# A change to a kernel

A Trainium2 kernel in Tile for eight cores. Each change is traced through the code before it is run; then its result is given, and at the end why.

## The inputs

From the reference program:

~~~python
kernel_name = 'mk_cond_resid_d1_seqx_r2_696c7f'
~~~

The reference program's inputs, by name, type and shape, before any split over the cores:

~~~text
x: bfloat16 [4, 1024, 512]
cond_256: bfloat16 [4, 128]
L0_cond_Wq: bfloat16 [512, 512]
L0_cond_Wk: bfloat16 [512, 512]
L0_cond_Wv: bfloat16 [512, 512]
L0_cond_Wo: bfloat16 [512, 512]
L0_cond_g1w: bfloat16 [512, 128]
L0_cond_g1b: bfloat16 [512]
L0_cond_b1w: bfloat16 [512, 128]
L0_cond_b1b: bfloat16 [512]
L0_cond_g2w: bfloat16 [512, 128]
L0_cond_g2b: bfloat16 [512]
L0_cond_b2w: bfloat16 [512, 128]
L0_cond_b2b: bfloat16 [512]
L0_cond_gate_w: bfloat16 [2048, 512]
L0_cond_hid_w: bfloat16 [2048, 512]
L0_cond_out_w: bfloat16 [512, 2048]
~~~

## The kernel

This version passes the check below.

~~~python
from contextlib import ExitStack
from itertools import chain
import concourse.bass as bass
from concourse import mybir
from concourse.libnrt import (
    PhysicalAddress,
    get_dma_mask_from_physical,
    logical_to_physical_core_id,
)
from concourse.masks import make_identity
from concourse.kernels.custom_comms.operand import DstId, remote_transfer
BF = mybir.dt.bfloat16
F32 = mybir.dt.float32
ALU = mybir.AluOpType
ACTF = mybir.ActivationFunctionType
ET = mybir.EngineType
P = 128
SC = 32.0 ** -0.5
EPS = 1e-6
SLOTS = (0, 1, 4, 5, 2, 3, 6, 7)
def input_shard_spec():
    eight = ("core_a", "core_b", "hbm")
    return {
        "x": (("core_a", "core_b"), None, None),
        "cond_256": (("core_a", "core_b"), None),
        "L0_cond_Wq": ("hbm", None),
        "L0_cond_Wk": ("hbm", None),
        "L0_cond_Wv": ("hbm", None),
        "L0_cond_gate_w": (eight, None),
        "L0_cond_hid_w": (eight, None),
        "L0_cond_out_w": (None, eight),
    }
def phys(arm, rank):
    base = arm.logical - arm.logical % 8
    return logical_to_physical_core_id(base + rank, arm.node_id_4, trn_type="TRN2")
def route(arm, rank):
    dst = phys(arm, rank)
    return PhysicalAddress.from_phys(dst, node_id=arm.node_id_4), get_dma_mask_from_physical(arm.pa.phys, dst)
def kernel(tc, ins, outs):
    nc = tc.nc
    W = {k[len("L0_cond_"):]: v for k, v in ins.items() if k.startswith("L0_cond_")}
    x, cond = ins["x"], ins["cond_256"]
    orow = outs[0][:, :, :].rearrange("b (h q) d -> (b h) q d", h=2)
    with ExitStack() as stack:
        stack.enter_context(tc.manual_schedule(engines={ET.PE, ET.Activation, ET.DVE, ET.Pool}))
        cp = stack.enter_context(tc.sbuf_pool(name="const", bufs=1))
        wp = stack.enter_context(tc.sbuf_pool(name="work", bufs=2))
        early_ctx = tc.sbuf_pool(name="early", bufs=1)
        ep = early_ctx.__enter__()
        pre_ctx = tc.psum_pool(name="pre", bufs=7)
        pp = pre_ctx.__enter__()
        every = cp.tile([P, 8, 3072], BF, name="every")
        PIECES = [(0, 2, 0, 512), (2, 1, 0, 512), (3, 1, 0, 256), (3, 1, 256, 512)]
        gats = {pc: cp.tile([P, 8, pc[1], pc[3] - pc[2]], BF, name=f"gat{i}") for i, pc in enumerate(PIECES)}
        ofull = [cp.tile([P, 2, 2, 256], BF, name=f"ofull{b}") for b in range(2)]
        mine = ep.tile([P, 3072], BF, name="mine")
        xs = ep.tile([P, 8, 512], BF, name="xs")
        gw = cp.tile([P, 4, 4, P], BF, name="gw")
        gb = cp.tile([P, 4, 4], BF, name="gb")
        tcol = cp.tile([P, 1], BF, name="tcol")
        wq = ep.tile([P, 2, 512], BF, name="wq")
        wk = ep.tile([P, 2, 512], BF, name="wk")
        wv = ep.tile([P, 2, 512], BF, name="wv")
        wg = ep.tile([P, 2, 512], BF, name="wg")
        wh = ep.tile([P, 2, 512], BF, name="wh")
        wd = ep.tile([P, 4, 256], BF, name="wd")
        wo = cp.tile([P, 4, 512], BF, name="wo")
        xo = cp.tile([P, 4, 512], BF, name="xo")
        ld = nc.sync.dma_start
        def xload(a):
            ld(out=xs[:, a:a + 2, :], in_=x[0, a * P:(a + 2) * P, :].rearrange("(t p) d -> p t d", p=P))
        def condload(i, n):
            ld(out=gw[:, i], in_=W[n + "w"].rearrange("(p c) t -> p c t", p=P))
            ld(out=gb[:, i], in_=W[n + "b"].rearrange("(p c) -> p c", p=P))
        def wload(t, n):
            ld(out=t[:], in_=W[n].rearrange("(a p) d -> p a d", p=P))
        xload(0)
        xload(4)
        ld(out=tcol[:], in_=cond[0, :].rearrange("(p o) -> p o", o=1))
        condload(0, "g1")
        condload(1, "b1")
        wload(wk, "Wk")
        wload(wq, "Wq")
        xload(2)
        xload(6)
        wload(wv, "Wv")
        wload(wg, "gate_w")
        wload(wh, "hid_w")
        wload(wd, "out_w")
        wload(wo, "Wo")
        condload(2, "g2")
        condload(3, "b2")
        pid = nc.sync.partition_id()
        own0 = nc.sync.snap((pid % 2) * 512)
        ld(out=xo[:], in_=x[0, bass.ds(own0, 512), :].rearrange("(t p) d -> p t d", p=P))
        ident = cp.tile([P, P], BF, name="ident")
        nhalf = cp.tile([P, 8], F32, name="nhalf")
        warm = cp.tile([P, 1], F32, name="warm")
        hot = cp.tile([P, 512], BF, name="hot")
        nc.vector.memset(hot[:], 0.0)
        vv = cp.tile([P, 8, 8, 33], BF, name="vv")
        nc.vector.memset(warm[:], 0.0)
        nc.scalar.activation(warm[:], warm[:], ACTF.Exp)
        nc.gpsimd.memset(nhalf[:], -0.5)
        make_identity(nc, ident[:])
        nc.gpsimd.memset(vv[:, :, :, 32:33], 1.0)
        ms = cp.tile([P, 8], F32, name="ms")
        rs = cp.tile([P, 8], F32, name="rs")
        xr = ep.tile([P, 8, 512], BF, name="xr")
        xnT = ep.tile([P, 4, 1024], BF, name="xnT")
        gbv = cp.tile([P, 4, 4], F32, name="gbv")
        gT = [cp.tile([P, 8, P], BF, name=f"gT{i}") for i in range(2)]
        wqT = ep.tile([P, 4, 256], BF, name="wqT")
        wkT = ep.tile([P, 4, 256], BF, name="wkT")
        wvT = ep.tile([P, 4, 256], BF, name="wvT")
        woT = cp.tile([P, 4, 512], BF, name="woT")
        qT = cp.tile([P, 2, 1024], BF, name="qT")
        kT = cp.tile([P, 2, 1024], BF, name="kT")
        def rms(ssq, rstd, n):
            v = wp.tile([P, 8], F32, name="rmsv")
            nc.vector.tensor_scalar(v[:, :n], ssq, 1.0 / 512, EPS, ALU.mult, ALU.add)
            nc.gpsimd.tensor_tensor(rstd, v[:, :n], nhalf[:, :n], ALU.pow)
        def sumsq(a):
            junk = wp.tile([P, 512], BF, name="junk")
            nc.scalar.activation(junk[:], xs[:, a], ACTF.Square, accum_out=ms[:, a:a + 1])
            junk = wp.tile([P, 512], BF, name="junkv")
            nc.vector.tensor_tensor_reduce(junk[:], xs[:, a + 1], xs[:, a + 1], 1.0, 0.0, ALU.mult, ALU.add, ms[:, a + 1:a + 2])
            rms(ms[:, a:a + 2], rs[:, a:a + 2], 2)
        def rescale(a):
            for t in (a, a + 1):
                nc.vector.tensor_scalar(xr[:, t], xs[:, t], rs[:, t:t + 1], None, ALU.mult)
        def copy(eng, dst, src):
            (nc.vector.tensor_copy if eng == "v" else nc.scalar.copy)(dst, src)
        def wtrans_group(pool, tag, dst, src, na, b0, per, eng, stride=False):
            pt = pool.tile([P, per, na * P], BF, name=tag)
            for b in range(per):
                for a in range(na):
                    s = src[:, a, b0 + b::4] if stride else src[:, a, (b0 + b) * P:(b0 + b + 1) * P]
                    nc.tensor.transpose(pt[:, b, a * P:(a + 1) * P], s, ident[:])
            copy(eng, dst[:, b0:b0 + per, :], pt[:])
        def cond_trans(pool, tag, i0, eng):
            pt = pool.tile([P, 8, P], BF, name=tag)
            for i in range(2):
                for c in range(4):
                    nc.tensor.transpose(pt[:, i * 4 + c], gw[:, i0 + i, c], ident[:])
            copy(eng, gT[i0 // 2][:], pt[:])
        def cond_mm(pool, tag, i0):
            pv = pool.tile([P, 8], F32, name=tag)
            for j in range(8):
                nc.tensor.matmul(pv[:, j:j + 1], gT[i0 // 2][:, j], tcol[:], start=j == 0, stop=True, skip_group_check=True)
            nc.vector.tensor_tensor(gbv[:, i0:i0 + 2].rearrange("p i c -> p (i c)"), pv[:],
                                    gb[:, i0:i0 + 2].rearrange("p i c -> p (i c)"), ALU.add)
        def affine(c, hb, src, eng):
            dst = xnT[:, c, hb * 512:(hb + 1) * 512]
            if eng == "a":
                nc.scalar.activation(dst, src, ACTF.Identity, bias=gbv[:, 1, c:c + 1], scale=gbv[:, 0, c:c + 1])
            else:
                nc.vector.tensor_scalar(dst, src, gbv[:, 0, c:c + 1], gbv[:, 1, c:c + 1], ALU.mult, ALU.add)
        def proj_mm(ps, w, quad, tb_, c):
            nc.tensor.matmul(ps[:], w[:, c, quad * P:(quad + 1) * P], xnT[:, c, tb_ * 512:(tb_ + 1) * 512], start=c == 0, stop=c == 3)
        def proj(dst, w, quad, tb_, key):
            ps = psm.tile([P, 512], F32, name="mm")
            for c in range(4):
                proj_mm(ps, w, quad, tb_, c)
            nc.vector.tensor_copy(dst[:, quad, tb_ * 512:(tb_ + 1) * 512], ps[:])
            done.add((key, quad, tb_))
            yield 1060
        def vproj(s):
            ps = psm.tile([P, 2, 256], F32, name="mm")
            for i in range(2):
                for c in range(4):
                    nc.tensor.matmul(ps[:, i], xnT[:, c, (s + i) * P:(s + i + 1) * P], wvT[:, c, :], start=c == 0, stop=c == 3)
            nc.vector.tensor_copy(vv[:, s:s + 2, :, 0:32], ps[:].rearrange("p s (h d) -> p s h d", h=8))
            done.update({("v", s), ("v", s + 1)})
            yield 1060
        def run(g):
            for _ in g:
                pass
        done = set()
        hpt = pp.tile([P, 512], F32, name="heat", bufs=1)
        def heat(n):
            for _ in range(n):
                nc.tensor.matmul(hpt[:], hot[:, 0:P], hot[:], start=True, stop=True)
        heat(10)
        sumsq(0)
        sumsq(4)
        rescale(0)
        rescale(4)
        pts = [pp.tile([P, 512], BF, name="pre") for c in range(4)]
        def xt(hs):
            for c in range(4):
                for s in (2 * hs, 2 * hs + 1):
                    nc.tensor.transpose(pts[c][:, s * P:(s + 1) * P], xr[:, SLOTS[s], c::4], ident[:])
        cond_trans(pp, "pre", 0, "a")
        xt(0)
        wtrans_group(pp, "pre", wkT, wk, 2, 0, 4, "a", True)
        xt(1)
        cond_mm(pp, "pre", 0)
        wtrans_group(pp, "pre", wqT, wq, 2, 0, 4, "a", True)
        for c in range(4):
            affine(c, 0, pts[c][:], "v")
        def sq_act(a):
            junk = wp.tile([P, 512], BF, name="junk")
            nc.scalar.activation(junk[:], xs[:, a], ACTF.Square, accum_out=ms[:, a:a + 1])
        def sq_dve(a):
            junk = wp.tile([P, 512], BF, name="junkv")
            nc.vector.tensor_tensor_reduce(junk[:], xs[:, a], xs[:, a], 1.0, 0.0, ALU.mult, ALU.add, ms[:, a:a + 1])
        sq_act(2)
        sq_act(6)
        sq_act(7)
        sq_dve(3)
        rms(ms[:, 2:4], rs[:, 2:4], 2)
        heat(2)
        psk = pp.tile([P, 512], F32, name="pre")
        for c in range(4):
            proj_mm(psk, wkT, 0, 0, c)
            if c < 3:
                heat(1)
        copy("v", kT[:, 0, 0:512], psk[:])
        psq = pp.tile([P, 512], F32, name="pre")
        for c in range(4):
            proj_mm(psq, wqT, 0, 0, c)
        copy("a", qT[:, 0, 0:512], psq[:])
        rms(ms[:, 6:8], rs[:, 6:8], 2)
        rescale(2)
        wtrans_group(pp, "pre", wvT, wv, 2, 0, 4, "v", True)
        rescale(6)
        heat(2)
        done.update({("k", 0, 0), ("q", 0, 0)})
        for gt in gats.values():
            nc.gpsimd.memzero(gt[:])
        pre_ctx.__exit__(None, None, None)
        pss = stack.enter_context(tc.psum_pool(name="ps_s", bufs=2, reuse_waits="tile"))
        psa = stack.enter_context(tc.psum_pool(name="ps_acc", bufs=2, reuse_waits="tile"))
        psm = stack.enter_context(tc.psum_pool(name="ps_mm", bufs=2, reuse_waits="tile"))
        cc = stack.enter_context(tc.collective(
            replica_groups=[list(range(8))],
            shared_outs=[every[:], ofull[0][:], ofull[1][:]] + [gt[:] for gt in gats.values()], sems=7))
        state = {}
        def filler_a():
            pt = [psm.tile([P, 2, 512], BF, name="mm") for _ in range(2)]
            for hc in range(2):
                for c in (2 * hc, 2 * hc + 1):
                    for s in range(4):
                        nc.tensor.transpose(pt[hc][:, c % 2, s * P:(s + 1) * P], xr[:, SLOTS[4 + s], c::4], ident[:])
                for c in (2 * hc, 2 * hc + 1):
                    affine(c, 1, pt[hc][:, c % 2], "v")
                yield 560
            yield from vproj(0)
            yield from proj(kT, wkT, 0, 1, "k")
            yield from vproj(2)
            mv = mine[:].rearrange("p (w k h) -> p w k h", w=3, k=4)
            for dst, src in ((mv[:, 0], wg), (mv[:, 1], wh)):
                wtrans_group(psm, "mm", dst, src, 2, 0, 4, "v", True)
                yield 560
            wtrans_group(psm, "mm", mine[:, 2048:3072].rearrange("p (k h) -> p k h", k=2), wd, 4, 0, 2, "v")
            yield 560
            done.add("mine")
            state["inc"] = cc.remote_dma_broadcast_einops(every[:], mine[:], remote_sem=cc.sems[0], repeat="R p f -> S p R f")
            yield from vproj(4)
            yield from proj(kT, wkT, 1, 0, "k")
            yield from proj(qT, wqT, 1, 0, "q")
            yield from vproj(6)
            yield from proj(kT, wkT, 1, 1, "k")
            for quad in range(2):
                yield from proj(qT, wqT, quad, 1, "q")
            done.add("early")
            for b0 in (0, 2):
                wtrans_group(psm, "mm", woT, wo, 4, b0, 2, "v")
                yield 560
            cond_trans(psm, "mm", 2, "v")
            yield 560
            cond_mm(psm, "mm", 2)
            yield 100
        ob = [cp.tile([P, 4, 256], BF, name=f"ob{b}") for b in range(2)]
        ms2 = cp.tile([P, 4], F32, name="ms2")
        rs2 = cp.tile([P, 4], F32, name="rs2")
        class Fill:
            def __init__(self):
                self.q = []
                self.debt = 0.0
            def one(self):
                try:
                    return next(self.q[0])
                except StopIteration:
                    self.q.pop(0)
                    return 0
            def step(self, ns):
                self.debt += ns
                while self.q and self.debt > 0:
                    self.debt -= abs(self.one())
                if not self.q:
                    self.debt = 0.0
            def until(self, key):
                while key not in done:
                    self.debt -= self.one()
            def drain(self):
                while self.q:
                    self.one()
        fill = Fill()
        units = [(b, (2 * q, 2 * q + 1), m) for b in range(2) for q in range(2) for m in range(8)]
        Sx, accs = {}, {}
        def emit_qk(u):
            b, ps, m = u
            quad = ps[0] // 2
            fill.until(("q", quad, b))
            fill.until(("k", quad, m // 4))
            S = [pss.tile([P, 2, 512], F32, name="S") for _ in ps]
            for n, p in enumerate(ps):
                for i in range(2):
                    h = 2 * p + i
                    r = slice(32 * (h % 4), 32 * (h % 4) + 32)
                    nc.tensor.matmul(S[n][:, i], kT[r, quad, m * P:(m + 1) * P], qT[r, quad, b * 512:(b + 1) * 512], start=True, stop=True)
            for n, p in enumerate(ps):
                pT = wp.tile([P, 2, 512], BF, name="pT", bufs=8)
                nc.scalar.activation(pT[:], S[n][:], ACTF.Exp, scale=SC)
                Sx[b, p, m] = pT
        def emit_pv(u):
            b, ps, m = u
            fill.until(("v", m))
            for p in ps:
                if m == 0:
                    accs[b, p] = psa.tile([P, 8, 33], F32, name="acc")
                acc = accs[b, p]
                pT = Sx.pop((b, p, m))
                for i in range(2):
                    for t in range(4):
                        k = i * 4 + t
                        nc.tensor.matmul(acc[:, k], pT[:, i, t * P:(t + 1) * P], vv[:, m, 2 * p + i], start=(m == 0 and k == 0), stop=m == 7, skip_group_check=True)
                if m == 7:
                    rec = wp.tile([P, 8], F32, name="rec")
                    nc.vector.reciprocal(rec[:], acc[:, :, 32])
                    dst = ob[b][:, :, p * 64:(p + 1) * 64].rearrange("p t (i d) -> p i t d", i=2)
                    nc.vector.tensor_tensor(
                        dst, acc[:, :, 0:32].rearrange("p (i t) d -> p i t d", i=2),
                        rec[:].rearrange("p (i t) -> p i t", i=2).unsqueeze(3).to_broadcast([P, 2, 4, 32]), ALU.mult)
        def exchange(b):
            for arm in tc.SwitchCoreId([ET.Pool], n=256):
                s = arm.logical % 2
                tr = []
                for d in range(2):
                    pa, mask = route(arm, arm.logical % 8 - s + d)
                    tr.append(remote_transfer(
                        dst_ids=[DstId(rid=pa.rid, pnc=pa.pnc)], dma_engine_mask=mask & (0xFF00 if d else 0xFF),
                        remote_sem=cc.sems[1 + b].sem, src=ob[b][:, 2 * d:2 * d + 2, :], dst=ofull[b][:, s]))
                cc.remote_dma_fused(tr)
        late = {}
        def mlp(b, ghpool, ghname, wide):
            lp = late["lp"]
            x1, xx = late["x1"], late["xx"]
            yield -3500
            cc.wait_inc(cc.sems[1 + b], 16, acquire=[ofull[b][:]])
            oT = lp.tile([P, 4, 256], BF, name="oT")
            pt = psm.tile([P, 4, 256], BF, name="mm")
            for c in range(4):
                for t in range(2):
                    nc.tensor.transpose(pt[:, c, t * P:(t + 1) * P], ofull[b][:, c // 2, t, (c % 2) * P:(c % 2 + 1) * P], ident[:])
            nc.vector.tensor_copy(oT[:], pt[:])
            yield 560
            yield -900
            xr2 = lp.tile([P, 2, 512], BF, name="xr2")
            for t in range(2):
                ps = psm.tile([P, 512], F32, name="mm")
                for c in range(4):
                    nc.tensor.matmul(ps[:], oT[:, c, t * P:(t + 1) * P], woT[:, c, :], start=c == 0, stop=c == 3)
                g = 2 * b + t
                nc.vector.tensor_tensor(x1[:, g], ps[:], xo[:, g], ALU.add)
                junk = lp.tile([P, 512], BF, name="junk2")
                if wide:
                    nc.scalar.activation(junk[:], x1[:, g], ACTF.Square, accum_out=ms2[:, g:g + 1])
                else:
                    nc.vector.tensor_tensor_reduce(junk[:], x1[:, g], x1[:, g], 1.0, 0.0, ALU.mult, ALU.add, ms2[:, g:g + 1])
                yield 1060
            rms(ms2[:, 2 * b:2 * b + 2], rs2[:, 2 * b:2 * b + 2], 2)
            for t in range(2):
                g = 2 * b + t
                nc.gpsimd.tensor_tensor(xx[:, g], x1[:, g], xo[:, g], ALU.add)
            yield -3500
            for t in range(2):
                g = 2 * b + t
                nc.vector.tensor_scalar(xr2[:, t], x1[:, g], rs2[:, g:g + 1], None, ALU.mult)
            x2T = lp.tile([P, 4, 256], BF, name="x2T")
            pt = psm.tile([P, 4, 256], BF, name="mm")
            for c in range(4):
                for t in range(2):
                    nc.tensor.transpose(pt[:, c, t * P:(t + 1) * P], xr2[:, t, c::4], ident[:])
            for c in range(4):
                nc.vector.tensor_scalar(x2T[:, c], pt[:, c], gbv[:, 2, c:c + 1], gbv[:, 3, c:c + 1], ALU.mult, ALU.add)
            yield 560
            yield -900
            h = lp.tile([P, 16, 256], BF, name="h")
            if b == 0:
                cc.wait_inc(cc.sems[0], state["inc"], acquire=[every[:]])
            h0 = 0
            while h0 < 16:
                n = 2 if "attn" in done and h0 % 2 == 0 else 1
                gh = (pss if "attn" in done else psm).tile([P, 2, n, 256], F32, name="S" if "attn" in done else "mm")
                for wi in range(2):
                    for q in range(n):
                        r, o = (h0 + q) // 2, ((h0 + q) % 2) * P
                        for k in range(4):
                            f = wi * 1024 + k * 256 + o
                            nc.tensor.matmul(gh[:, wi, q], every[:, r, f:f + P], x2T[:, k], start=k == 0, stop=k == 3)
                th = lp.tile([P, n, 256], BF, name="th", bufs=3)
                nc.scalar.activation(th[:], gh[:, 0], ACTF.Tanh, scale=0.5)
                t1 = lp.tile([P, n, 256], F32, name="t1", bufs=3)
                nc.vector.scalar_tensor_tensor(t1[:], th[:], 1.0, gh[:, 0], ALU.add, ALU.mult)
                nc.vector.scalar_tensor_tensor(h[:, h0:h0 + n], t1[:], 0.5, gh[:, 1], ALU.mult, ALU.mult)
                h0 += n
                yield 1070 * n
            done.add(("h", b))
            res = lp.tile([P, 2, 512], BF, name="res")
            pieces = [(0, 0, 512), (1, 0, 256), (1, 256, 512)] if wide else [(0, 0, 512), (1, 0, 512)]
            for t, c0, c1 in pieces:
                ps = psm.tile([P, 512], F32, name="mm")
                for hc in range(16):
                    r, o = hc // 2, 2048 + (hc % 2) * 512
                    nc.tensor.matmul(ps[:, c0:c1], h[:, hc, t * P:(t + 1) * P], every[:, r, o + c0:o + c1], start=hc == 0, stop=hc == 15)
                    yield 0.52 * (c1 - c0)
                nc.vector.tensor_tensor(res[:, t, c0:c1], ps[:, c0:c1], xx[:, 2 * b + t, c0:c1], ALU.add)
                if wide:
                    sem = cc.sems[4 + t + (c0 > 0)]
                    send(2 * b + t, 1, c0, c1, res[:, t:t + 1, c0:c1], sem)
                    recv(2 * b + t, 1, c0, c1, sem)
            if not wide:
                send(0, 2, 0, 512, res[:], cc.sems[3])
        stores = []
        def store(dst, src):
            st = nc.sync.dma_start(out=dst, in_=src)
            for other in stores:
                tc.declare_no_dep(st.ins, other.ins, reason="output stores are disjoint")
            stores.append(st)
        def send(g, n, c0, c1, src, sem):
            for arm in tc.SwitchCoreId([ET.Pool], n=256):
                rank = arm.logical % 8
                if rank:
                    pa, mask = route(arm, 0)
                    cc.remote_dma(gats[g, n, c0, c1][:, rank], src, remote_sem=sem, pid=pa.pnc, routing_id=pa.rid, dma_engine_mask=mask)
            store(orow[0, g * P:(g + n) * P, c0:c1].rearrange("(t p) d -> p t d", p=P), src)
        def recv(g, n, c0, c1, sem):
            for arm in tc.SwitchCoreId([ET.Pool], n=256):
                if arm.logical % 8 == 0:
                    tot = sum(bin(get_dma_mask_from_physical(phys(arm, r), arm.pa.phys)).count("1") for r in range(1, 8))
                    cc.wait_inc(sem, tot, acquire=[gats[g, n, c0, c1][:]])
            for t in range(n):
                store(orow[1:8, (g + t) * P:(g + t + 1) * P, c0:c1].rearrange("r p d -> p r d"), gats[g, n, c0, c1][:, 1:8, t])
        def late_recv():
            recv(0, 2, 0, 512, cc.sems[3])
            yield 0
        LAG = 4
        fill.q.append(filler_a())
        nq = npv = 0
        issued = consumed = clock = 0
        for i in range(len(units) + LAG):
            if i < len(units):
                clock += len(units[i][1])
            else:
                clock += 1
            while nq < len(units) and issued + len(units[nq][1]) <= clock + 1:
                u = units[nq]
                if u == (1, (0, 1), 0):
                    fill.until("early")
                    early_ctx.__exit__(None, None, None)
                    late["lp"] = lp = stack.enter_context(tc.sbuf_pool(name="late", bufs=2, reuse_waits="tile"))
                    late["x1"] = lp.tile([P, 4, 512], F32, name="x1", bufs=1)
                    late["xx"] = lp.tile([P, 4, 512], F32, name="xx", bufs=1)
                emit_qk(u)
                nq += 1
                issued += len(u[1])
            while npv < len(units) and consumed + len(units[npv][1]) <= clock - LAG:
                u = units[npv]
                emit_pv(u)
                npv += 1
                consumed += len(u[1])
                if u == (0, (2, 3), 7):
                    exchange(0)
                    fill.q.append(chain(mlp(0, psm, "mm", False), late_recv()))
                if u == units[-1]:
                    exchange(1)
            if i < 31:
                fill.step(1100 if i == 0 else 1350 if i < 8 else 700 if i < 17 else 1000 if i < 21 else 1600)
        while npv < len(units):
            emit_pv(units[npv])
            npv += 1
            if npv == len(units):
                exchange(1)
        done.add("attn")
        last = mlp(1, pss, "S", True)
        pauses = 0
        for ns in last:
            if ns < 0:
                fill.step(-ns)
                pauses += 1
            if pauses == 4:
                fill.drain()
        fill.drain()
~~~

## The check

Each version is built for the chip and then run in the instruction-level simulator with its race detector on. The run must end, and the outputs must be finite and agree with the reference within bounds. A version can fail by a data race, a semaphore race, a deadlock, NaN or inf, wrong values, a read of memory that it has not written, or a refusal by the build. The simulator fills memory that was never written with NaN and refuses most reads of bytes that still belong to an earlier tile. Tile gives a tile its slot at its first write; tiles of one tag take their slots in the order in which the code first writes them, while other ready work may be reordered; a deadlock over slots is found when the kernel is built.

## Change 1, to the kernel above

~~~diff
--- before.py
+++ after.py
@@ -17,6 +17,8 @@
 P = 128
 SC = 32.0 ** -0.5
 EPS = 1e-6
+REC_LO, REC_HI = 1e-18, 1e18
+I32 = mybir.dt.int32
 SLOTS = (0, 1, 4, 5, 2, 3, 6, 7)
 def input_shard_spec():
     eight = ("core_a", "core_b", "hbm")
@@ -45,6 +47,7 @@
         stack.enter_context(tc.manual_schedule(engines={ET.PE, ET.Activation, ET.DVE, ET.Pool}))
         cp = stack.enter_context(tc.sbuf_pool(name="const", bufs=1))
         wp = stack.enter_context(tc.sbuf_pool(name="work", bufs=2))
+        fb = stack.enter_context(tc.sbuf_pool(name="fb", bufs=1))
         early_ctx = tc.sbuf_pool(name="early", bufs=1)
         ep = early_ctx.__enter__()
         pre_ctx = tc.psum_pool(name="pre", bufs=7)
@@ -273,6 +276,11 @@
             cond_mm(psm, "mm", 2)
             yield 100
         ob = [cp.tile([P, 4, 256], BF, name=f"ob{b}") for b in range(2)]
+        recs = [cp.tile([P, 4, 8], F32, name=f"recs{b}") for b in range(2)]
+        cnt = cp.tile([P, 2], BF, name="cnt")
+        ones = cp.tile([P, 1], BF, name="ones")
+        nc.gpsimd.memset(ones[:], 1.0)
+        flag = cp.tile([1, 2], I32, name="flag")
         ms2 = cp.tile([P, 4], F32, name="ms2")
         rs2 = cp.tile([P, 4], F32, name="rs2")
         class Fill:
@@ -328,12 +336,49 @@
                         k = i * 4 + t
                         nc.tensor.matmul(acc[:, k], pT[:, i, t * P:(t + 1) * P], vv[:, m, 2 * p + i], start=(m == 0 and k == 0), stop=m == 7, skip_group_check=True)
                 if m == 7:
-                    rec = wp.tile([P, 8], F32, name="rec")
-                    nc.vector.reciprocal(rec[:], acc[:, :, 32])
+                    rec = recs[b][:, p]
+                    nc.vector.reciprocal(rec, acc[:, :, 32])
                     dst = ob[b][:, :, p * 64:(p + 1) * 64].rearrange("p t (i d) -> p i t d", i=2)
                     nc.vector.tensor_tensor(
                         dst, acc[:, :, 0:32].rearrange("p (i t) d -> p i t d", i=2),
-                        rec[:].rearrange("p (i t) -> p i t", i=2).unsqueeze(3).to_broadcast([P, 2, 4, 32]), ALU.mult)
+                        rec.rearrange("p (i t) -> p i t", i=2).unsqueeze(3).to_broadcast([P, 2, 4, 32]), ALU.mult)
+        def guard_count(b):
+            t = wp.tile([P, 32], F32, name="gt")
+            r = recs[b][:].rearrange("p a k -> p (a k)")
+            nc.vector.tensor_scalar(t[:], r, REC_LO, None, ALU.is_ge)
+            nc.vector.scalar_tensor_tensor(t[:], r, REC_HI, t[:], ALU.is_le, ALU.mult, accum_out=cnt[:, b:b + 1])
+        def guard_flag(b):
+            ps = psm.tile([1, 1], F32, name="mm")
+            nc.tensor.matmul(ps[:], cnt[:, b:b + 1], ones[:], start=True, stop=True)
+            nc.vector.tensor_copy(flag[:, b:b + 1], ps[:])
+        def guard(b):
+            v = nc.values_load(flag[:, b:b + 1], engines=[ET.PE, ET.Activation, ET.DVE], min_val=0, max_val=4096)
+            with tc.If(v < 4096, preferred_fallthrough_block=False):
+                for h in range(8):
+                    r = slice(32 * (h % 4), 32 * (h % 4) + 32)
+                    for t in range(4):
+                        q0 = b * 512 + t * P
+                        mx = fb.tile([P, 8], F32, name="fmx")
+                        pT = fb.tile([P, 2, 512], BF, name="fp")
+                        S = [psm.tile([P, 512], F32, name="mm") for _ in range(2)]
+                        for i in range(2):
+                            nc.tensor.matmul(S[i][:], qT[r, h // 4, q0:q0 + P], kT[r, h // 4, i * 512:(i + 1) * 512], start=True, stop=True)
+                            nc.vector.reduce_max(mx[:, i:i + 1], S[i][:], axis=mybir.AxisListType.X)
+                        nc.vector.tensor_tensor(mx[:, 2:3], mx[:, 0:1], mx[:, 1:2], ALU.max)
+                        nc.vector.tensor_scalar(mx[:, 3:4], mx[:, 2:3], -SC, None, ALU.mult)
+                        for i in range(2):
+                            nc.scalar.activation(pT[:, i], S[i][:], ACTF.Exp, bias=mx[:, 3:4], scale=SC, accum_out=mx[:, 4 + i:5 + i])
+                        nc.vector.tensor_tensor(mx[:, 6:7], mx[:, 4:5], mx[:, 5:6], ALU.add)
+                        nc.vector.reciprocal(mx[:, 7:8], mx[:, 6:7])
+                        pt = psm.tile([P, 8, P], BF, name="mm")
+                        for m in range(8):
+                            nc.tensor.transpose(pt[:, m], pT[:, m // 4, (m % 4) * P:(m % 4 + 1) * P], ident[:])
+                        pn = fb.tile([P, 2, 512], BF, name="fn")
+                        nc.vector.tensor_copy(pn[:].rearrange("p i q -> p (i q)"), pt[:].rearrange("p m q -> p (m q)"))
+                        po = psm.tile([P, 32], F32, name="mm")
+                        for m in range(8):
+                            nc.tensor.matmul(po[:], pn[:, m // 4, (m % 4) * P:(m % 4 + 1) * P], vv[:, m, h, 0:32], start=m == 0, stop=m == 7)
+                        nc.vector.tensor_scalar(ob[b][:, t, h * 32:(h + 1) * 32], po[:], mx[:, 7:8], None, ALU.mult)
         def exchange(b):
             for arm in tc.SwitchCoreId([ET.Pool], n=256):
                 s = arm.logical % 2
@@ -375,10 +420,10 @@
             for t in range(2):
                 g = 2 * b + t
                 nc.gpsimd.tensor_tensor(xx[:, g], x1[:, g], xo[:, g], ALU.add)
-            yield -3500
             for t in range(2):
                 g = 2 * b + t
                 nc.vector.tensor_scalar(xr2[:, t], x1[:, g], rs2[:, g:g + 1], None, ALU.mult)
+            yield -3500
             x2T = lp.tile([P, 4, 256], BF, name="x2T")
             pt = psm.tile([P, 4, 256], BF, name="mm")
             for c in range(4):
@@ -473,18 +518,25 @@
                 npv += 1
                 consumed += len(u[1])
                 if u == (0, (2, 3), 7):
+                    guard_count(0)
+                elif u == (1, (0, 1), 0):
+                    guard_flag(0)
+                elif u == (1, (0, 1), 1):
+                    guard(0)
                     exchange(0)
                     fill.q.append(chain(mlp(0, psm, "mm", False), late_recv()))
-                if u == units[-1]:
-                    exchange(1)
             if i < 31:
                 fill.step(1100 if i == 0 else 1350 if i < 8 else 700 if i < 17 else 1000 if i < 21 else 1600)
         while npv < len(units):
             emit_pv(units[npv])
             npv += 1
-            if npv == len(units):
-                exchange(1)
         done.add("attn")
+        guard_count(1)
+        fill.step(2140)
+        guard_flag(1)
+        fill.step(1600)
+        guard(1)
+        exchange(1)
         last = mlp(1, pss, "S", True)
         pauses = 0
         for ns in last:
~~~

### Trace

1. Hunks in order.
   - Constants `REC_LO`, `REC_HI`, `I32` are added.
   - SBUF pool `fb`, bufs=1, opens between `work` and `early`.
   - Const tiles `recs`, `cnt` (BF), `ones` and `flag` (int32 [1,2]) are added, with a Pool memset of `ones`.
   - `emit_pv` writes reciprocals to `recs[b][:, p]`; tag `rec` goes.
   - `guard_count`, `guard_flag` and `guard` are new: DVE, PE, ACT, psm tag `mm`, work tag `gt`, fb tags `fmx`, `fp`, `fn`.
   - `yield -3500` in `mlp` moves below the `xr2` scaling.
   - `exchange(0)` and the `mlp(0)` append move from unit 15's PV to unit 17's. `exchange(1)` moves after `guard(1)`, with two `fill.step` calls before it.

2. SBUF space, as the total is large. Const before: every 49152, gats 32768, ofull 4096, gw 4096, wo 4096, xo 4096, ident 256, hot 1024, vv 4224, gT 4096, woT 4096, qT 4096, kT 4096, ob 4096, small tiles about 320; this makes 124608. The new const tiles are 256+32+32+32=352, giving 124960. Work: junk 2048, junkv 2048, rmsv 64, pT 16384, gt 256 = 20800. fb: 32+2048+2048 = 4128. These make 149888.
   Early: mine 6144, xs 8192, five weights 10240, wd 2048, xr 8192, xnT 8192, three transposed weights 6144 = 49152, for 199040. Late: x1 and xx 16384, oT 4096, xr2 4096, junk2 2048, x2T 4096, h 16384, th 3072, t1 6144, res 4096 = 60416, for 210304. The Trainium skill's SBUF page gives about 208 KiB usable. It fits with about 2,500 to spare.

3. Are all of `recs[b]` written before `guard_count(b)` reads 32 columns? `rec = recs[b][:, p]` is written at m==7 for each p. `guard_count(0)` follows `emit_pv` of (0,(2,3),7), so p=0..3 are done; `guard_count(1)` follows the last PV. Both sides run on DVE, and Tile orders them. Closed.

4. The count. `t` is 1.0 where r ≥ 1e-18, then (r ≤ 1e18)·t is summed into `cnt`: at most 32 per partition, exact in BF. `guard_flag`: lhsT [128,1], rhs [128,1], out [1,1], 128·32=4096, fp32 in one bank, start=True. The copy to int32 is exact. Does `accum_out` into a BF column meet a builder check? Every earlier `accum_out` goes to F32 (`ms`, `ms2`). The printed lines show no refusal and the Trainium skill does not say; this stays an open risk. Should the sum mean something else and come out below 4096, `v < 4096` merely takes the fallback, which step 6 checks.

5. Engines of the If. `values_load` names PE, Activation and DVE; the body uses only `nc.tensor`, `nc.vector` and `nc.scalar`. Pool is absent from both, and `exchange` comes after. `ones` is written on Pool long before; `ident`, `qT`, `kT`, `vv` live in `const`, so the closing of `early` does not touch them.

6. Is the fallback right, and its slots satisfiable? For h=0, t=0: S[0], S[1] are [128,512] F32, one bank each, filling both psm slots. Row maxima go to mx 0 and 1, the joined max to 2, −SC·max to 3. The exponentials read S and write pT, with sums to 4 and 5; mx 7 is their reciprocal. `pt`, 8·128 BF = 2048 bytes, takes S[0]'s slot, whose last reader is the exp for i=0, needing nothing from `pt`. `po` takes S[1]'s slot after the exp for i=1. The next t's S[0] waits for the copy to `pn`, its S[1] for the `po` scaling. No cycle. `fmx`, `fp` and `fn` at bufs=1 wait only on earlier readers.
   For h=7, t=3: r = 96:128, quad 1, output column 224, which is p=3, i=1 in `emit_pv`'s layout p*64+i*32. Key block m of pT is transposed into pt[:, m] and multiplied with vv[:, m, h]. Correct, and every mx column read is written first. Each VectorE instruction takes one PSUM tensor at most.

7. A psm tile left open by the filler across the If would be fatal: mlp's output loop yields between matmuls with `ps` live, and S[0], S[1] need both slots. Where does the filler stand?
   Units have length 2, so unit j's QK is at i=j and its PV at i=j+2 up to unit 29. `filler_a` costs 1120+4240+6360+1680+1780=15180. The budget through i=14 is 1100+9450+4900=15450, so it is exhausted and debt is zero. `guard_flag(0)` comes at i=18 and `guard(0)` at i=19, with psm empty.

8. mlp(0) begins at i=19. Its budget is 1000 at i=19 and 20, then ten of 1600: 18000. Its costs are 3500, 560, 900, 2120, 3500, 560, 900 = 12040, then 1070 per gate chunk. Six chunks reach 18460, h0=6, debt −460. Each chunk's `gh` is fully consumed by DVE lines emitted before the yield. After `done.add("attn")`, `fill.step(2140)` leaves 1680: one chunk with n=2 from `pss`, debt −460, h0=8. `guard_flag(1)` takes one psm slot. `fill.step(1600)` leaves 1140: one more chunk, h0=10. The output loop has not begun when `guard(1)` arrives, so no `ps` is open.

9. Could the later `exchange(1)` close a cycle across cores? What now precedes it is mlp(0)'s gate work, which needs `sems[1]` from every peer's `exchange(0)` and `sems[0]` from the broadcast; both are sent earlier on every core. `recv(0, …)` still sits behind the remaining filler, drained at the fourth pause of mlp(1), after `exchange(1)`. No cycle.

10. Ordering of `ob[b]`: the normal write and the fallback write are both on DVE with Tile edges, and the remote DMA of `ob[b]` is emitted after the If. Semaphore indices and totals are unchanged. The moved `yield -3500` leaves four negative yields, so `pauses == 4` still occurs; `xr2` is merely scaled before the pause, and `rs2` is written by `rms` before it.

11. ACT tables: the body uses Exp only, and later Tanh shares that set on the Trainium skill's ScalarE page. PSUM: acc groups open across `guard(0)` are in `psa`, in banks disjoint from psm, so the fallback's start flags do not clear their bits.

12. Weighing. No certain fault was found. The riskiest new access is the pair S[0], S[1] in `guard(1)` while mlp(0) is suspended; the line `yield 1070 * n`, after the last read of `gh`, closes it. The residual doubt is a build check on the BF `accum_out`, or on a runtime If inside manual scheduling. The forecast is that the version should pass.

Verdict before the run: it passes the check (chance of passing: 64 in 100).

### Result

The version passed the check.

## Why change 1 passed

A near version deadlocked:

~~~text
concourse.bass_interp.DeadlockException: Deadlock detected!
Tile pT_1047 (needed by I-1040, BassTileConditionalBlock from kernel.py::355) is waiting for a slot of tag 'pT' (without tag= or offset=, a tile's tag is its name) of pool 'work' (bufs=8); only 4 of that tag's slots are held (by pT_1008, pT_1010, pT_977, pT_979), but this control-flow block can't start until as many are free as its body uses.
If the tiles on a line above must be live at the same time, raise bufs= for their tag or give some of them another tag.
[cut]
~~~

From that version to this one:

~~~diff
--- before.py
+++ after.py
@@ -48,4 +48,5 @@
         cp = stack.enter_context(tc.sbuf_pool(name="const", bufs=1))
         wp = stack.enter_context(tc.sbuf_pool(name="work", bufs=2))
+        fb = stack.enter_context(tc.sbuf_pool(name="fb", bufs=1))
         early_ctx = tc.sbuf_pool(name="early", bufs=1)
         ep = early_ctx.__enter__()
@@ -358,22 +359,25 @@
                     for t in range(4):
                         q0 = b * 512 + t * P
-                        S = pss.tile([P, 2, 512], F32, name="S")
+                        mx = fb.tile([P, 8], F32, name="fmx")
+                        pT = fb.tile([P, 2, 512], BF, name="fp")
+                        S = [psm.tile([P, 512], F32, name="mm") for _ in range(2)]
                         for i in range(2):
-                            nc.tensor.matmul(S[:, i], qT[r, h // 4, q0:q0 + P], kT[r, h // 4, i * 512:(i + 1) * 512], start=True, stop=True)
-                        mx = wp.tile([P, 4], F32, name="mx")
-                        nc.vector.reduce_max(mx[:, 0:1], S[:].rearrange("p i q -> p (i q)"), axis=mybir.AxisListType.X)
-                        nc.vector.tensor_scalar(mx[:, 1:2], mx[:, 0:1], -SC, None, ALU.mult)
-                        pT = wp.tile([P, 2, 512], BF, name="pT", bufs=8)
-                        nc.scalar.activation(pT[:], S[:], ACTF.Exp, bias=mx[:, 1:2], scale=SC, accum_out=mx[:, 2:3])
-                        nc.vector.reciprocal(mx[:, 3:4], mx[:, 2:3])
+                            nc.tensor.matmul(S[i][:], qT[r, h // 4, q0:q0 + P], kT[r, h // 4, i * 512:(i + 1) * 512], start=True, stop=True)
+                            nc.vector.reduce_max(mx[:, i:i + 1], S[i][:], axis=mybir.AxisListType.X)
+                        nc.vector.tensor_tensor(mx[:, 2:3], mx[:, 0:1], mx[:, 1:2], ALU.max)
+                        nc.vector.tensor_scalar(mx[:, 3:4], mx[:, 2:3], -SC, None, ALU.mult)
+                        for i in range(2):
+                            nc.scalar.activation(pT[:, i], S[i][:], ACTF.Exp, bias=mx[:, 3:4], scale=SC, accum_out=mx[:, 4 + i:5 + i])
+                        nc.vector.tensor_tensor(mx[:, 6:7], mx[:, 4:5], mx[:, 5:6], ALU.add)
+                        nc.vector.reciprocal(mx[:, 7:8], mx[:, 6:7])
                         pt = psm.tile([P, 8, P], BF, name="mm")
                         for m in range(8):
                             nc.tensor.transpose(pt[:, m], pT[:, m // 4, (m % 4) * P:(m % 4 + 1) * P], ident[:])
-                        pn = wp.tile([P, 2, 512], BF, name="pT", bufs=8)
+                        pn = fb.tile([P, 2, 512], BF, name="fn")
                         nc.vector.tensor_copy(pn[:].rearrange("p i q -> p (i q)"), pt[:].rearrange("p m q -> p (m q)"))
                         po = psm.tile([P, 32], F32, name="mm")
                         for m in range(8):
                             nc.tensor.matmul(po[:], pn[:, m // 4, (m % 4) * P:(m % 4 + 1) * P], vv[:, m, h, 0:32], start=m == 0, stop=m == 7)
-                        nc.vector.tensor_scalar(ob[b][:, t, h * 32:(h + 1) * 32], po[:], mx[:, 3:4], None, ALU.mult)
+                        nc.vector.tensor_scalar(ob[b][:, t, h * 32:(h + 1) * 32], po[:], mx[:, 7:8], None, ALU.mult)
         def exchange(b):
             for arm in tc.SwitchCoreId([ET.Pool], n=256):
~~~

The place most easily broken is `guard(0)`, a runtime `tc.If` amid the attention pipeline. The rule comes from the message: the control-flow block "can't start until as many are free as its body uses".

`guard(0)` is emitted after the PV of unit 17, in trip i=19. By then `emit_qk` has run for units 18 and 19, each leaving two `pT` tiles in `Sx`; their PV readers are emitted only after the block. At `guard(1)` every PV has already been emitted and no `pT` tile has a reader behind the block, so the block in the message is `guard(0)` and those four tiles are the four holders it lists.

In the near version the body drew both `pT` and `pn` from `wp` under tag `pT` with `bufs=8`. With four of eight held, the entry condition could not be met: the holders are released by code behind the block. The message names the conditional block as the waiter.

Here `fb = stack.enter_context(tc.sbuf_pool(name="fb", bufs=1))` with `fmx`, `fp` and `fn` gives the body tags that nothing outside it uses, so all are free at entry. The scores moved from `pss` to `psm`. Both `psm` slots can be free: `filler_a` has ended before `guard(0)`, and at `guard(1)` `mlp(0)` stands at `yield 1070 * n`, before its output loop opens a `ps`.

On a chip. No chip run of this version is shown, and a pass in the simulator leaves that open.

The trace in hindsight. The forecast was right. Steps 7 and 8 decided it: they ask what the suspended filler holds when the block is reached and find no open `psm` tile. A recount gives the same 15180 against 15450, 18000, 12040 and h0 of 6, 8, 10; step 2's 210304 also holds. One detail of step 9 is false: it has `sems[1]` fed by every peer's `exchange(0)`, but `route(arm, arm.logical % 8 - s + d)` with d of 0 and 1 reaches only the core itself and its pair partner, so two cores feed it. The step's conclusion that there is no cycle stands, as both send earlier. What is missing is the entry rule for SBUF tags and the four `pT` tiles live across `guard(0)`; step 6 treats `fb` only inside the body, and step 12 ranks `guard(1)` above `guard(0)`. The pass settles step 4's doubt about the BF `accum_out` and step 12's about an If under manual scheduling, for the builder and simulator only. Whether the check's inputs ever enter the fallback is not shown; its arithmetic is not run as far as printed.

To carry over. When a runtime conditional block is put into a software pipeline, list for each tag its body allocates the tiles already live whose last reader is emitted after the block, and check that the remaining slots are as many as the tiles of that tag the body allocates, or, where it allocates more than `bufs` as here, that all of the tag's slots are free.
